# A change to a kernel

A Trainium2 kernel in raw Bass. Each change is traced through the code before it is run; then its result is given, and at the end why.

## The inputs

From the reference program:

~~~python
kernel_name = 'mk_seq_postln_d1_jaxref_r4_eec7fc'
_drawn_inputs = setup_inputs
def setup_inputs(seed: int=0):
    np.random.seed(seed)
    _w = jnp.asarray
    def _L0_attn_setup():
        import jax, jax.numpy as jnp
        import numpy as np
        B, T, C = (2, 512, 256)
        N_HEAD = 16
        HEAD_DIM = C // N_HEAD
        ATTN_MODE = 'local'
        LOCAL_ATTN_CTX = 64
        def build_mask(n, attn_mode, local_attn_ctx):
            i = jnp.arange(n)[:, None]
            j = jnp.arange(n)[None, :]
            causal = j <= i
            if attn_mode == 'all':
                return causal
            if attn_mode == 'local':
                return causal & (j >= i - local_attn_ctx)
            if attn_mode == 'strided':
                return causal & (j % local_attn_ctx == 0)
            raise ValueError(attn_mode)
        key = jax.random.key(seed)
        k1, k2, k3 = jax.random.split(key, 3)
        s = 0.02
        return {'x': jax.random.normal(k1, (B, T, C), dtype=jnp.float32), 'W_attn': jax.random.normal(k2, (C, 3 * C), dtype=jnp.float32) * s, 'b_attn': jnp.zeros((3 * C,), dtype=jnp.float32), 'W_proj': jax.random.normal(k3, (C, C), dtype=jnp.float32) * s, 'b_proj': jnp.zeros((C,), dtype=jnp.float32)}
    _L0_attn_in = _L0_attn_setup()
    def _L0_ffn_setup():
        import jax, jax.numpy as jnp
        import numpy as np
        LN_EPS = 1e-12
        key = jax.random.key(seed)
        ks = jax.random.split(key, 8)
        B, S, H, I, E = (4, 512, 256, 1024, 8)
        sH = 1.0 / np.sqrt(H)
        sI = 1.0 / np.sqrt(I)
        return {'hidden_states': jax.random.normal(ks[0], (B, S, H), dtype=jnp.float32), 'Wr': jax.random.uniform(ks[1], (E, H), jnp.float32, -sH, sH), 'W1': jax.random.uniform(ks[2], (E, H, I), jnp.float32, -sH, sH), 'b1': jax.random.uniform(ks[3], (E, I), jnp.float32, -sH, sH), 'Wo': jax.random.uniform(ks[4], (I, H), jnp.float32, -sI, sI), 'bo': jax.random.uniform(ks[5], (H,), jnp.float32, -sI, sI), 'gamma': jnp.ones((H,), jnp.float32), 'beta': jnp.zeros((H,), jnp.float32)}
    _L0_ffn_in = _L0_ffn_setup()
    _d = {'L0_attn_x': _L0_attn_in['x'], 'L0_attn_W_attn': _L0_attn_in['W_attn'], 'L0_attn_b_attn': _L0_attn_in['b_attn'], 'L0_attn_W_proj': _L0_attn_in['W_proj'], 'L0_attn_b_proj': _L0_attn_in['b_proj'], 'L0_ffn_Wr': _L0_ffn_in['Wr'], 'L0_ffn_W1': _L0_ffn_in['W1'], 'L0_ffn_b1': _L0_ffn_in['b1'], 'L0_ffn_Wo': _L0_ffn_in['Wo'], 'L0_ffn_bo': _L0_ffn_in['bo'], 'L0_ffn_gamma': _L0_ffn_in['gamma'], 'L0_ffn_beta': _L0_ffn_in['beta']}
    _x0 = _d['L0_attn_x']
    _d['L0_attn_x'] = jax.random.normal(jax.random.fold_in(jax.random.key(seed), 1), (2, 2048, 256), dtype=_x0.dtype)
    del _x0
    return _d
def setup_inputs(seed=0):
    import zlib
    import numpy as np
    out = dict(_drawn_inputs(seed))
    spreads = {'L0_attn_b_attn': (0.0, 0.1),
     'L0_attn_b_proj': (0.0, 0.1),
     'L0_ffn_gamma': (1.0, 0.2),
     'L0_ffn_beta': (0.0, 0.1)}
    factors = {'L0_attn_W_attn': 3.177, 'L0_ffn_b1': 8.0, 'L0_ffn_bo': 5.907}
    for name, (base, spread) in spreads.items():
        noise = np.random.default_rng([zlib.crc32(name.encode()), seed]).standard_normal(out[name].shape)
        drawn = base * np.exp(spread * noise) if base else spread * noise
        out[name] = jnp.asarray(drawn.astype(out[name].dtype))
    for name, factor in factors.items():
        out[name] = (out[name] * factor).astype(out[name].dtype)
    return out
~~~

## The kernel

This version passes the check below. Parts that the changes do not touch are left out, as marked.

~~~python
import concourse.bass as bass
from concourse import mybir
from contextlib import ExitStack
def attention_then_routed_ffn(
    nc: bass.Bass,
    x: bass.AP,
    w_attn: bass.AP,
    b_attn: bass.AP,
    w_proj: bass.AP,
    b_proj: bass.AP,
    w_router: bass.AP,
    w1: bass.AP,
# ... lines 13 to 18 left out
):
# ... lines 20 to 23 left out
    AX = mybir.AxisListType
    P = 128
    B, T, C = x.shape
    E, _, I = w1.shape
# ... lines 28 to 32 left out
    TILES = N // P
    SEQ = T // P
    CC = C // P
# ... lines 36 to 41 left out
    LEAD = 4
# ... lines 43 to 53 left out
    W_UP = 64.0
    W_DOWN = 1.0 / W_UP
# ... lines 56 to 61 left out
    UNITS = E * CC
# ... lines 63 to 69 left out
    def wait(eng, sem, count):
        if not isinstance(count, int) or count > 0:
            eng.wait_ge(sem, count)
    ctx = ExitStack()
    with ctx:
        def sb(name, shape, dt):
            return ctx.enter_context(nc.sbuf_tensor(name, shape, dt))
        def sem(name):
            return ctx.enter_context(nc.semaphore(name))
# ... lines 79 to 81 left out
        wp = [sb(f"wp_{s}", [P, CC, C + E], f16) for s in ("hi", "lo")]
# ... lines 83 to 85 left out
        wp_in = w1s[1][:, UNITS - 5, :].bitcast(f32).rearrange("p (k c) -> p k c", c=C)
        wpT = w1s[1][:, UNITS - 6, :].bitcast(f32).rearrange("p (c r) -> p c r", c=CC)
        bvT, bpT = (w1s[1][:, UNITS - 7, n * 2 * C:(n + 1) * 2 * C].bitcast(f32).rearrange("p (k t) -> p k t", k=CC)
# ... lines 89 to 93 left out
        bp = sb("bp", [P, C], f32)
# ... lines 95 to 97 left out
        wr_in = sb("wr_in", [E, C], f32)
        wr_mean = sb("wr_mean", [E, 1], f32)
        lb = sb("lb", [P, E], f32)
        wrT = sb("wrT", [P, CC, E], f32)
# ... lines 102 to 108 left out
        before = sb("before", [P, P], bf16)
# ... lines 110 to 144 left out
        lx = sb("lx", [P, 4, E], f32)
# ... lines 146 to 211 left out
        ps = ctx.enter_context(nc.psum_tensor("ps", [P, 8, 512], f32))
        def ps_x(t):
            return ps[:, 0 if t >= LEAD else 4 + t % 2, 0:CC * P].rearrange("p (k t) -> p k t", k=CC)
        def ps_qk(t):
            return ps[:, 6 if t < LEAD and t % 2 else 0, :].rearrange("p (w m t) -> p w m t", w=2, m=CC)
        ps_proj = ps[:, 1, 0:C + E]
        ps_v = ps[:, 1, 0:C + E]
        ps_s = [ps[:, k, :] for k in (2, 5, 2, 3)]
        ps_t = [ps[:, k, :] for k in (4, 5, 3, 4)]
        ps_num = ps[:, 6, 0:UNITS_T * BLK].rearrange("p (u q) -> p u q", u=UNITS_T)
        ps_den = ps[:, 6, 448:448 + BLK]
# ... lines 223 to 232 stand in the diff
        ps_sx = [ps[:, 6 + k, 0:CC * P].rearrange("p (k t) -> p k t", k=CC) for k in range(2)]
        qk_w_ld, v_w_ld, attn_w_ld = sem("qk_w_ld"), sem("v_w_ld"), sem("attn_w_ld")
        small_ld, ffn_w_ld = sem("small_ld"), sem("ffn_w_ld")
        xin_ld = [sem(f"xin_ld{k}") for k in range(3)]
        rows_st = [sem(f"rows_st{k}") for k in range(2)]
        qk_st = [sem(f"qk_st{k}") for k in range(2)]
# ... lines 239 to 244 left out
        consts_done, consts_step, masks_done, zeros_done, less_step = sem("consts_done"), sem("consts_step"), sem("masks_done"), sem("zeros_done"), sem("less_step")
# ... lines 246 to 248 left out
        whi_done, wlo_done, bqkl_done = sem("whi_done"), sem("wlo_done"), sem("bqkl_done")
        centre_step, turned_out, bias_done, lb_done = sem("centre_step"), sem("turned_out"), sem("bias_done"), sem("lb_done")
        setupT_done, setupT_out = sem("setupT_done"), sem("setupT_out")
        xT_done, xh_done, xl_done = sem("xT_done"), sem("xh_done"), sem("xl_done")
        qk_done, qkh_done, qkl_done = sem("qk_done"), sem("qkh_done"), sem("qkl_done")
        v_done, v_out = sem("v_done"), sem("v_out")
# ... lines 255 to 261 left out
        lx_done, lg_done = sem("lx_done"), sem("lg_done")
# ... lines 263 to 279 left out
        QK_LOADS, ATTN_LOADS, SMALL_LOADS, FFN_LOADS = 2, 3, 2, 4
        QK_STORES, ROW_STORES = 6, 3
        N_CONSTS = 1
        def apart(eng):
            eng.wait_ge(attn_w_ld, 16 * ATTN_LOADS)
        def a_tile(t):
            return 0 <= t < TILES
        def upto(t):
            return min(t + 1, TILES)
        FIRST, LAST = -LEAD, TILES + 2
        def unit(step):
            return step % CC, step // CC, 2 * (step % CC) + step // CC
        def stack_loads(g):
            return sum(4 + 2 * (n > 0) for n in range(g % 2, g + 1, 2))
        def turned(it):
            if it < 0:
                return range(min(it + LEAD + (it > FIRST), LEAD), min(it + LEAD + 2, LEAD))
# ... lines 297 to 315 left out
        def _(sp):
# ... lines 317 to 323 left out
            sp.dma_start(bv[:, :], b_attn[2 * C:3 * C].unsqueeze(0).broadcast_to([P, C])).then_inc(attn_w_ld, 16)
            sp.dma_start(wp_in, w_proj.rearrange("(k p) n -> p k n", p=P)).then_inc(attn_w_ld, 16)
            sp.dma_start(bp[:, :], b_proj.unsqueeze(0).broadcast_to([P, C])).then_inc(attn_w_ld, 16)
# ... lines 327 to 361 left out
            for it in range(FIRST, LAST + 1):
                m = it
                if a_tile(m):
                    sp.wait_ge(v_out, m + 1)
# ... lines 366 to 368 left out
                    if a_tile(m + 1):
# ... lines 370 to 372 left out
                if it % 2 == 0 and a_tile(it + 2):
# ... lines 374 to 376 left out
                if it % 2 == 1 and it > 0 and a_tile(it + 1):
                    stacks_end((it + 1) // 2)
                n = it + LEAD + 2
                if a_tile(n) and n > 2:
                    wait(sp, xT_done, n - 2)
                    wait(sp, y_done, n + 1 - XRING)
                    if 6 <= n < XRING:
                        sp.wait_ge(wlo_done, 2)
                    sp.dma_start(xin[n % XRING], x_rows[n]).then_inc(xin_ld[n % 3], 16)
                n = it + 1
                if a_tile(n):
# ... lines 388 to 390 left out
                if it == FIRST + 2:
# ... lines 392 to 400 left out
                if n % 2 == 1 and a_tile(n):
# ... lines 402 to 445 left out
        def _(pool):
            step = [0]
            def link(ins):
                step[0] += 1
                ins.then_inc(consts_step, 1)
                pool.wait_ge(consts_step, step[0])
# ... lines 452 to 459 left out
                link(nc.gpsimd.affine_select(
                    out=mask_w.rearrange("p (t k) -> p t k", k=P), in_=mask_w.rearrange("p (t k) -> p t k", k=P),
                    compare_op=ALU.is_ge, fill=MASKED, base=base, pattern=[[0, 2], [sign, P]], channel_multiplier=-sign))
            link(nc.gpsimd.memset(ident_w, 0.0))
            link(nc.gpsimd.affine_select(
                out=ident_w.rearrange("p (t k) -> p t k", k=BLK), in_=ident_w.rearrange("p (t k) -> p t k", k=BLK),
# ... lines 466 to 471 stand in the diff
                link(nc.gpsimd.tensor_copy(
                    last_rows[:, b, :, :, :],
                    mask_w[ALIGNED:P, 0:P].unsqueeze(1).unsqueeze(1).broadcast_to([P - ALIGNED, STRIPS, CC, P])))
                link(nc.gpsimd.affine_select(
                    out=last_rows[:, b, :, :, :], in_=last_rows[:, b, :, :, :], compare_op=ALU.not_equal, fill=-ONE,
                    base=ALIGNED - MROWS - STRIPS * b, pattern=[[-1, STRIPS], [-2 * STRIPS, CC], [0, P]],
# ... lines 478 to 531 left out
            count_up(second[:, :].rearrange("p (t h) -> p t h", h=2), [[0, MIXED], [HALF, 2]]).then_inc(consts_done, 1)
            pool.wait_ge(consts_done, N_CONSTS)
# ... lines 534 to 538 left out
            pool.wait_ge(attn_w_ld, 16 * ATTN_LOADS)
            for it in range(FIRST, LAST + 1):
                n = it - 3
                if a_tile(n):
# ... lines 543 to 551 left out
                if a_tile(n):
                    pool.wait_ge(mv_done, n + 1)
                    wait(pool, x1_done, n)
                    nc.gpsimd.tensor_tensor(less_mean[:, :], zero[:, :], meanvar[:, 0:1], ALU.subtract)
                    nc.gpsimd.tensor_tensor(veps[:, :], meanvar[:, 1:2], eps_outer[:, :], ALU.add)\
# ... lines 557 to 560 left out
                    nc.gpsimd.tensor_tensor(shift_by[:, :], less_mean[:, :], rstd[:, :], ALU.mult)\
                        .then_inc(shift_done, 1)
                n = it - 1
                if a_tile(n):
                    if n == 0:
                        pool.wait_ge(bias_done, 1)
                    pool.wait_ge(xT_done, n + 1)
                    nc.gpsimd.tensor_tensor(xin[n % XRING], xin[n % XRING], bp[:, :], ALU.add).then_inc(xrb_done, 1)
                n = it - 2
                if a_tile(n) and n >= 2:
                    wait(pool, disp_st[n % 2], 16 * (n // 2))
                    wait(pool, number_done, n - 2)
                    nc.gpsimd.tensor_tensor(row[n % 2][:, C:ROW], row[n % 2][:, C:ROW], two_tiles[:, :], ALU.add)\
                        .then_inc(number_done, 1)
                n = it - 1
                if a_tile(n):
# ... lines 577 to 580 left out
                    nc.gpsimd.tensor_tensor(attT[1][:, :, :], att[:, :, :], attT[0][:, :, :], ALU.subtract)\
                        .then_inc(al_done, 1)
            pool.wait_ge(ffn_w_ld, 16 * FFN_LOADS)
            def body3(j, p, load, up, down, norm, emit):
                if down:
# ... lines 586 to 588 left out
                    nc.gpsimd.tensor_tensor(x_past[p], xr[p].unsqueeze(1).broadcast_to([P, 2, C]), past_bias[:, :, :], ALU.add)\
                        .then_inc(x_past_done, 1)
                if norm:
                    pool.wait_ge(mva_done, j)
                    wait(pool, z_done, j - 1)
                    nc.gpsimd.tensor_tensor(ve_a[:, :], mv_a[:, 1:2], eps_ffn[:, :], ALU.add)\
# ... lines 595 to 606 left out
                if norm:
                    pool.wait_ge(mvb_done, j)
                    wait(pool, fin_done, j - 1)
                    nc.gpsimd.tensor_tensor(ve_b[:, :], mv_b[:, 1:2], eps_outer[:, :], ALU.add)\
# ... lines 611 to 616 left out
        def _(act):
            act.dma_start(wr_in[:, :], w_router).then_inc(small_ld, 16)
            act.dma_start(b1_in[:, :], b1.rearrange("e (k p) -> (e k) p", p=P)).then_inc(small_ld, 16)
            act.wait_ge(qk_w_ld, 16 * QK_LOADS)
            nc.scalar.activation(wa[0][:, :, 0:2 * C], wa_in[:, :, 0:2 * C], ACT.Copy, scale=W_UP).then_inc(whi_done, 1)
            act.wait_ge(bqk_clear, 1)
            nc.scalar.activation(bqk[0:1, :], bqk_in[:, :], ACT.Copy, scale=W_UP).then_inc(whi_done, 1)
            for it in range(FIRST, LAST + 1):
                def exps(step):
                    u = unit(step)[2]
                    if it == step == 0:
# ... lines 628 to 630 left out
                    act.wait_ge(st_done, 4 * it + step + 1)
                    wait(act, pv_done, 4 * it + step - 3)
                    nc.scalar.activation(probs[:, u, :, :, :], ps_t[step].rearrange("p (i e q) -> p i e q", i=STRIPS, e=2),
                                         ACT.Exp, scale=SCALE).then_inc(exp_done, 1)
                def maxima_rows(b):
                    q = qs[it // 2 % 2][ALIGNED:P, :, it % 2 * P + b * BLK:it % 2 * P + b * BLK + BLK]
                    nc.scalar.activation(q.rearrange("p (i h) n -> p i h n", i=STRIPS),
                                         ps_mx.rearrange("p e m n -> p (e m) n").unsqueeze(1)
                                         .broadcast_to([P - ALIGNED, STRIPS, 2 * CC, BLK]),
                                         ACT.Copy, scale=1.0 / ONE).then_inc(mxT_out, 1)
                new, sent = it + LEAD, it - 3
                for t in turned(it):
                    act.wait_ge(xT_done, t + 1)
                    wait(act, v_done, t - 3)
                    nc.scalar.activation(xT[t % 4][0][:, :, :], ps_x(t), ACT.Copy).then_inc(xh_done, 1)
                n = it - 1
                if a_tile(n):
                    piece, cols = n // 2, slice(n % 2 * I // 2, (n % 2 + 1) * I // 2)
                    act.wait_ge(w1_ld[n % 2], 16 * (n // 2 + 1))
                    nc.scalar.activation(w1s[0][:, piece, cols], w1_in[:, cols], ACT.Copy, scale=W_UP)\
                        .then_inc(w1h_done, 1)
                if a_tile(sent):
# ... lines 653 to 655 left out
                    nc.scalar.activation(row[sent % 2][:, 0:C], y[sent % 2][:, :], ACT.Identity, bias=shift_by[:, :], scale=rstd[:, :])\
                        .then_inc(x1_done, 1)
                if it == FIRST + 1:
                    act.wait_ge(v_w_ld, 16)
                    nc.scalar.activation(wa[0][:, :, 2 * C:3 * C], wa_in[:, :, 2 * C:3 * C], ACT.Copy, scale=W_UP)\
                        .then_inc(whi_done, 1)
                if it == FIRST + 2:
                    act.wait_ge(setupT_done, 1)
                    ps_wrT = ps[:, 1, 0:CC * E].rearrange("p (k e) -> p k e", k=CC)
# ... lines 665 to 675 stand in the diff
                        .then_inc(whi_done, 1)
                if a_tile(it + 1):
                    m = it + 1
                    act.wait_ge(v_done, m + 1)
                    if m == 0:
                        act.wait_ge(consts_done, N_CONSTS)
# ... lines 682 to 687 stand in the diff
                cur = a_tile(it)
                if cur:
                    act.wait_ge(mxT_done, it + 1)
                    maxima_rows(0)
                    maxima_rows(1)
                    exps(0)
                n = it - 1
                if a_tile(n):
                    act.wait_ge(rdenT_done, n + 1)
                    wait(act, att_done, n)
                    nc.scalar.activation(rdenT[:, :, :], ps_rden, ACT.Copy).then_inc(rdenT_out, 1)
                if a_tile(new):
                    act.wait_ge(qk_done, new + 1)
                    wait(act, qk_st[new // 2 % 2], 16 * QK_STORES * (new // 4))
                    nc.scalar.activation(qk[new // 2 % 2][0][:, :, :, new % 2 * P:new % 2 * P + P].rearrange("p w m t -> p (w m) t"),
                                         ps_qk(new).rearrange("p w m t -> p (w m) t"), ACT.Copy, scale=W_DOWN)\
                        .then_inc(qkh_done, 1)
                if it == FIRST + 1:
                    act.wait_ge(last_done, 1)
                    for e, t in ((0, 0), (0, 1), (1, 0), (1, 1)):
                        last = nc.scalar.activation(window_rows(0, 0, e, t), last_rows[:, 0, :, :, :], ACT.Copy)
                    last.then_inc(window_done[0], 1)
                if cur:
                    exps(1)
# ... lines 712 to 717 stand in the diff
                    wait(act, h_done, 2 * j + 2)
                    nc.scalar.activation(sT[p][0][:, :, :], ps_sx[p], ACT.Copy).then_inc(sh_done, 1)
                if up:
                    if j + 1 == TILES:
                        act.wait_ge(slots_known, 2)
                    owners = [act.value_load(expert[0:1, n:n + 1], min_val=0, max_val=E - 1) for n in entries(j + 1)]
                    width = P // len(owners)
                    wait(act, hl_done, 2 * j)
                    for half in range(2):
                        act.wait_ge(h_done, 2 * j + 3 + half)
                        ics = range(half * IC // 2, (half + 1) * IC // 2)
                        for ic in ics:
                            col = (ic % (IC // 2)) * P
                            for n, e in enumerate(owners):
                                last = nc.scalar.activation(
                                    g[1 - p][:, ic, n * width:(n + 1) * width],
                                    ps_h[1 - p][:, half, col + n * width:col + (n + 1) * width], ACT.Gelu,
                                    bias=b1T[:, bass.ds(e * IC + ic, 1)], scale=W_DOWN)
# ... lines 736 to 738 left out
                        nc.scalar.activation(h[1 - p][0][:, ics[0]:ics[-1] + 1, :],
                                             g[1 - p][:, ics[0]:ics[-1] + 1, :], ACT.Copy).then_inc(hh_done, 1)
# ... lines 741 to 744 left out
        def _(dve):
            dve.wait_ge(ident_done, 1)
            nc.vector.tensor_reduce(less[:, :], ident[:, 1:P:4], AX.X, ALU.add).then_inc(less_step, 1)
            dve.wait_ge(less_step, 1)
            nc.vector.tensor_scalar(less[:, :], less[:, :], -1.0, None, ALU.mult).then_inc(less_step, 1)
            dve.wait_ge(less_step, 2)
            nc.vector.memset(ks[0][0:ALIGNED, 0, :, 0:BLK], 0.0).then_inc(zeros_done, 1)
            dve.wait_ge(whi_done, 1)
            for k in range(CC):
# ... lines 754 to 765 stand in the diff
                        return
                    u = unit(step)[2]
                    dve.wait_ge(s_done, 4 * it + step + 1)
                    wait(dve, mxT_done, it - 1)
                    at = MROWS - ALIGNED + STRIPS * u
                    nc.vector.tensor_reduce(mx[it % 2][:, at:at + STRIPS],
                                            ps_s[step].rearrange("p (i k) -> p i k", k=P), AX.X, ALU.max)\
                        .then_inc(mx_done, 1)
                new, done, old = it + LEAD, it - 1, it - 2
                def router_x(m):
                    dve.wait_ge(v_out, m + 1)
                    wait(dve, lg_done, m - 3)
                    nc.vector.tensor_tensor(lx[:, m % 4, :], ps_v[:, C:C + E], lb[:, :], ALU.add).then_inc(lx_done, 1)
                maxima(0)
                maxima(1)
                for t in turned(it):
                    dve.wait_ge(xh_done, t + 1)
                    wait(dve, v_done, t - 3)
                    nc.vector.tensor_tensor(xT[t % 4][1][:, :, :], ps_x(t), xT[t % 4][0][:, :, :], ALU.subtract)\
                        .then_inc(xl_done, 1)
                if a_tile(old):
# ... lines 787 to 789 left out
                    nc.vector.scalar_tensor_tensor(y[old % 2][:, :], ps_proj[:, 0:C], W_DOWN, xin[old % XRING],
                                                   ALU.mult, ALU.add).then_inc(y_done, 1)
                    dve.wait_ge(lx_done, old + 1)
                    wait(dve, pick_done, old)
                    nc.vector.tensor_tensor(logits[:, :], ps_proj[:, C:C + E], lx[:, old % 4, :], ALU.add).then_inc(lg_done, 1)
                    dve.wait_ge(y_done, old + 1)
                    nc.vector.bn_stats(stats[:, :], y[old % 2][:, :]).then_inc(bn_done, 1)
                    apart(dve)
                    dve.wait_ge(bn_done, old + 1)
                    wait(dve, rstd_done, old)
                    nc.vector.bn_aggr(meanvar[:, :], stats[:, :]).then_inc(mv_done, 1)
                if it == FIRST:
# ... lines 802 to 809 stand in the diff
                    wait(dve, rdenp_done, done)
                    nc.vector.reciprocal(rden[:, :], ps_den).then_inc(rden_done, 1)
                    dve.wait_ge(rden_done, done + 1)
                    nc.vector.tensor_copy(rden_hi[:, :], rden[:, :]).then_inc(rdenh_done, 1)
# ... lines 814 to 820 stand in the diff
                    nc.vector.tensor_reduce(top[:, :], logits[:, :], AX.X, ALU.max).then_inc(top_done, 1)
                    dve.wait_ge(top_done, old + 1)
                    nc.vector.scalar_tensor_tensor(pick[:, :], logits[:, :], top[:, :], desc[:, :],
                                                   ALU.is_equal, ALU.mult).then_inc(pick_done, 1)
                    dve.wait_ge(pick_done, old + 1)
                    nc.vector.tensor_reduce(first[:, :], pick[:, :], AX.X, ALU.max).then_inc(first_done, 1)
# ... lines 827 to 830 left out
                if a_tile(done):
                    piece, cols = done // 2, slice(done % 2 * I // 2, (done % 2 + 1) * I // 2)
                    dve.wait_ge(w1h_done, done + 1)
                    nc.vector.scalar_tensor_tensor(w1s[1][:, piece, cols], w1_in[:, cols], W_UP,
                                                   w1s[0][:, piece, cols], ALU.mult, ALU.subtract)\
                        .then_inc(w1l_done, 1)
                if a_tile(old):
                    dve.wait_ge(rank_done, old + 1)
                    nc.vector.tensor_tensor(place[old % 2][:, :, :], ps_rank,
                                            place[1 - old % 2][:, 1:2, :].broadcast_to([P, 2, E]), ALU.add)\
# ... lines 841 to 843 left out
                    nc.vector.tensor_tensor(placed[:, :], place[old % 2][:, 0, :], onehot[:, :], ALU.mult)\
# ... lines 845 to 848 left out
                    nc.vector.tensor_reduce(slot_of[old % 2][:, :], placed[:, :], AX.X, ALU.max).then_inc(slot_done, 1)
                if a_tile(done):
                    dve.wait_ge(rdenT_out, done + 1)
                    wait(dve, al_done, done)
                    nc.vector.tensor_tensor(att[:, :, :], ps_num, rdenT[:, :, :], ALU.mult).then_inc(att_done, 1)
                if a_tile(new):
# ... lines 855 to 858 left out
                    nc.vector.scalar_tensor_tensor(lo, ps_qk(new).rearrange("p w m t -> p (w m) t"), W_DOWN, hi,
                                                   ALU.mult, ALU.subtract)\
                        .then_inc(qkl_done, 1)
                if it == FIRST + 1:
# ... lines 863 to 866 left out
                    dve.wait_ge(whi_done, 3)
                    for k in range(CC):
                        last = nc.vector.scalar_tensor_tensor(wa[1][:, k, 2 * C:3 * C], wa_in[:, k, 2 * C:3 * C], W_UP,
                                                              wa[0][:, k, 2 * C:3 * C], ALU.mult, ALU.subtract)
                    last.then_inc(wlo_done, 1)
                if it == FIRST + 2:
                    dve.wait_ge(setupT_out, 1)
                    nc.vector.scalar_tensor_tensor(wa[1][:, :, 3 * C:3 * C + E],
                                                   ps[:, 1, 0:CC * E].rearrange("p (k e) -> p k e", k=CC), W_UP,
                                                   wa[0][:, :, 3 * C:3 * C + E], ALU.mult, ALU.subtract).then_inc(wlo_done, 1)
# ... lines 877 to 896 stand in the diff
                                                   wo[0][:, wo_piece(it), :], ALU.mult, ALU.subtract).then_inc(wlo_done, 1)
            step = [0]
            def link(ins):
                step[0] += 1
                ins.then_inc(table_step, 1)
                dve.wait_ge(table_step, step[0])
            dve.wait_ge(place_done, TILES)
            nc.vector.tensor_copy(pad_at[:, :], next_slot[0:1, :]).then_inc(pads_known, 1)
            link(nc.vector.tensor_tensor(total[:, :], next_slot[0:1, :], region_at[:, :], ALU.subtract))
# ... lines 906 to 909 left out
            nc.vector.tensor_reduce(halves[:, :], over, AX.X, ALU.add)
            nc.vector.tensor_reduce(tiles_up[:, :], over[:, :, 0:2 * TILES:2], AX.X, ALU.add)
            link(nc.vector.tensor_reduce(count[:, 0:E], full_runs, AX.X, ALU.add))
            link(nc.vector.tensor_tensor(count[:, 2 * E:3 * E], halves[:, :], tiles_up[:, :], ALU.subtract))
            link(nc.vector.tensor_tensor(count[:, E:2 * E], count[:, 2 * E:3 * E], count[:, 0:E], ALU.subtract))
            link(nc.vector.tensor_tensor(count[:, 2 * E:3 * E], tiles_up[:, :], count[:, 2 * E:3 * E], ALU.subtract))
            nc.vector.scalar_tensor_tensor(
                begin[:, E:3 * E].rearrange("p (a e) -> p a e", a=2), count[:, 0:E].unsqueeze(1).broadcast_to([1, 2, E]),
                float(P), region_at[:, :].unsqueeze(1).broadcast_to([1, 2, E]), ALU.mult, ALU.add)
            link(nc.vector.tensor_tensor_scan(upto_s[:, 1:SOURCES + 1], ones_e[:, :], count[:, :], 0.0, ALU.mult, ALU.add))
            link(nc.vector.scalar_tensor_tensor(shift[:, :], upto_s[:, :], -float(P), begin[:, :], ALU.mult, ALU.add))
            nc.vector.tensor_tensor(skip[:, :], shift[:, 1:SOURCES + 1], shift[:, 0:SOURCES], ALU.subtract)
            def place_runs(number, passed, skips, a, b):
# ... lines 923 to 925 left out
                link(nc.vector.tensor_tensor(skips, passed, skip[:, :].unsqueeze(1).broadcast_to([1, n, SOURCES]), ALU.mult))
                link(nc.vector.tensor_reduce(offset[:, a:b], skips, AX.X, ALU.add))
                link(nc.vector.scalar_tensor_tensor(base_f[:, a:b], number, float(P), offset[:, a:b], ALU.mult, ALU.add))
            def name_experts(passed, a, b):
                link(nc.vector.tensor_reduce(expert_f[:, a:b], passed[:, :, 0:SOURCES - 1], AX.X, ALU.add))
                for n in (E, 2 * E):
                    link(nc.vector.scalar_tensor_tensor(expert_f[:, a:b], passed[:, :, n - 1], -float(E), expert_f[:, a:b],
                                                        ALU.mult, ALU.add))
# ... lines 934 to 937 left out
            link(nc.vector.tensor_scalar(cut[:, :], upto_s[:, 2 * E:2 * E + 1], -float(TILES), 0.0, ALU.add, ALU.max))
            nc.vector.tensor_scalar(cut2[:, :], cut[:, :], 2.0, float(TILES), ALU.mult, ALU.add)
            link(nc.vector.tensor_scalar(taken[:, :], half_up[:, :], cut[:, :], -1.0, ALU.min, ALU.mult))
            nc.vector.tensor_tensor(tail_no[:, :], half_no[:, :], taken[:, :], ALU.add)
            link(nc.vector.scalar_tensor_tensor(in_run[:, :], half_no[:, :], cut2[:, :], second[:, :], ALU.is_lt, ALU.mult))
            place_runs(tail_no[:, :], past_t, skipped_t, TILES, ENTRIES)
            link(nc.vector.tensor_tensor(base_f[:, TILES:ENTRIES], base_f[:, TILES:ENTRIES], in_run[:, :], ALU.add))
            nc.vector.tensor_copy(base[:, TILES:ENTRIES], base_f[:, TILES:ENTRIES]).then_inc(bases_known, 1)
            name_experts(past_t, TILES, ENTRIES)
            def body3(j, p, load, up, down, norm, emit):
                def split(t, buf, half):
# ... lines 949 to 951 left out
                    nc.vector.tensor_tensor(h[buf][1][:, a:b, :], g[buf][:, a:b, :], h[buf][0][:, a:b, :],
                                            ALU.subtract).then_inc(hl_done, 1)
                if norm:
# ... lines 955 to 957 left out
                    nc.vector.scalar_tensor_tensor(y2, ps_y[1 - p], W_DOWN, xbo[1 - p],
                                                   ALU.mult, ALU.add).then_inc(y2_done, 1)
# ... lines 960 to 967 left out
                if emit:
                    dve.wait_ge(rsb_done, j - 1)
                    wait(dve, out_st[p], 16 * ((j - 2) // 2))
                    nc.vector.tensor_scalar(fin[p], z, mv_b[:, 0:1], rs_b[:, :],
                                            ALU.subtract, ALU.mult).then_inc(fin_done, 1)
                if load:
                    dve.wait_ge(sh_done, j + 3)
                    wait(dve, h_done, 2 * j + 2)
                    nc.vector.tensor_tensor(sT[p][1][:, :, :], ps_sx[p], sT[p][0][:, :, :], ALU.subtract)\
                        .then_inc(sl_done, 1)
                if norm:
# ... lines 979 to 984 left out
                    nc.vector.scalar_tensor_tensor(ng, y2, mv_a[:, 0:1], gam[:, :],
                                                   ALU.subtract, ALU.mult).then_inc(ng_done, 1)
# ... lines 987 to 989 left out
                    nc.vector.scalar_tensor_tensor(z, ng, rs_a[:, :], xbe[1 - p],
                                                   ALU.mult, ALU.add).then_inc(z_done, 1)
# ... lines 992 to 1001 left out
        def _(pe):
            mm = nc.tensor.matmul
            def product(dst, left, right, start=True, stop=True):
                terms = [(l, r) for k in range(len(left)) for l, r in
                         ((left[k][0], right[k][0]), (left[k][1], right[k][0]), (left[k][0], right[k][1]))]
                for n, (l, r) in enumerate(terms):
                    last = mm(dst, l, r, start=start and n == 0, stop=stop and n == len(terms) - 1)
# ... lines 1009 to 1014 left out
            for it in range(FIRST, LAST + 1):
                def scores(step):
                    if not a_tile(it):
                        return
                    c, b, u = unit(step)
# ... lines 1020 to 1025 stand in the diff
                    if step in (1, 3):
                        wait(pe, exp_done, 4 * (it - 1) + (2 if step == 1 else 3))
                    if step == 2:
                        pe.wait_ge(mx_done, 4 * it + 1)
                    first = first_block(it, b)
                    if first:
                        mm(ps_s[step].rearrange("p (i k) -> p i k", i=STRIPS), ones_b[0:1, :],
                           shut[:, :].unsqueeze(1).broadcast_to([1, STRIPS, P]),
                           start=True, stop=False, skip_group_check=True)
                    for i in range(STRIPS):
                        for e in range(2):
                            last = mm(ps_s[step][BLK * e:BLK * e + BLK, i * P:(i + 1) * P],
# ... lines 1038 to 1041 left out
                def scores_t(step):
                    if not a_tile(it):
                        return
                    c, b, u = unit(step)
                    pe.wait_ge(mxT_out, 2 * it + b + 1)
                    if step in (0, 3):
                        wait(pe, exp_done, 4 * it + step // 3)
                    first = first_block(it, b)
                    if first:
                        mm(ps_t[step].rearrange("p (i q) -> p i q", i=STRIPS), shut[:, :],
                           ones_b[0:1, :].unsqueeze(1).broadcast_to([1, STRIPS, P]),
                           start=True, stop=False, skip_group_check=True)
                    for i in range(STRIPS):
                        for e in range(2):
                            at = i * P + e * BLK
                            last = mm(ps_t[step][:, at:at + BLK], keys(it, c, i, e, b), queries(it, c, i, e, b),
                                      start=i + e == 0 and not first, stop=i + e == STRIPS, skip_group_check=True)
                    last.then_inc(st_done, 1)
                done, old, new = it - 1, it - 2, it + LEAD
                def values(step):
                    if not a_tile(done):
                        return
                    c, b, u = unit(step)
                    pe.wait_ge(exp_done, 4 * done + step + 1)
                    if step == 0:
                        pe.wait_ge(vtop_ld[done % 2], 16 * (done // 2 + 1))
                        if done > 0:
                            pe.wait_ge(vlow_ld[done % 2], 16 * ((done + 1) // 2))
                        wait(pe, att_done, done)
                    v = (v_odd if b else v_even)[done % VRING]
                    for e in range(2):
                        for i in range(STRIPS):
                            mm(ps_num[32 * i:32 * i + 32, u, :], v[:, STRIPS * c + i, HD * e:HD * e + 2 * HD],
                               probs[:, u, i, e, :], start=step + e == 0, stop=e == 1,
                               tile_position=(0, 32 * i), skip_group_check=True)
                        for i in range(STRIPS):
                            last = mm(ps_den[32 * i:32 * i + 32, :], sel[:, 2 * u + e, :], probs[:, u, i, e, :],
                                      start=False, stop=step == UNITS_T - 1 and e == 1,
# ... lines 1080 to 1095 left out
                if a_tile(old):
                    pe.wait_ge(al_done, old + 1)
                    wait(pe, v_out, upto(it))
                    wait(pe, lx_done, upto(it))
                    wait(pe, place_done, old)
                    if old == 0:
                        pe.wait_ge(wlo_done, 4)
                    product(ps_proj, [tuple(attT[s][:, 2 * c:2 * c + 2, :].rearrange("p b q -> p (b q)") for s in range(2))
                                      for c in range(CC)],
                            [(wp[0][:, c, :], wp[1][:, c, :]) for c in range(CC)]).then_inc(proj_done, 1)
                scores(2)
                scores(3)
                values(2)
                values(3)
                if a_tile(it + 1):
                    m = it + 1
# ... lines 1112 to 1119 stand in the diff
                        last = nc.tensor.transpose(ps_mx[:, :, m, :], mx[it % 2][:, :], ident_b[:, :])
                    last.then_inc(mxT_done, 1)
                def queries_keys(ms):
                    if not a_tile(new):
                        return
                    if ms[0] == 0:
                        pe.wait_ge(xl_done, new + 1)
                        if it == FIRST:
                            pe.wait_ge(wlo_done, 1)
# ... lines 1129 to 1131 left out
                    for m in ms:
# ... lines 1133 to 1135 left out
                                [(xT[new % 4][0][:, k, :], xT[new % 4][1][:, k, :]) for k in range(CC)], stop=False)
                        if it == FIRST and m == 0:
                            pe.wait_ge(bqkl_done, 1)
                        last = mm(dst, bqk[:, cols], ones16[:, :], start=False, stop=True)
                    if ms[-1] == 2 * CC - 1:
                        last.then_inc(qk_done, 1)
# ... lines 1142 to 1147 stand in the diff
                            last = mm(ps_rden[r, u, :], spread[:, u, r], rden_parts[:, :], start=True, stop=True,
                                      tile_position=(0, 32 * i), skip_group_check=True)
                    last.then_inc(rdenT_done, 1)
                queries_keys((3,))
                if it == FIRST:
                    pe.wait_ge(small_ld, 16 * SMALL_LOADS)
                    pe.wait_ge(centre_step, 3)
                    for k in range(CC):
                        nc.tensor.transpose(ps[:, 1, k * E:(k + 1) * E], wr_in[:, k * P:(k + 1) * P], ident[0:E, 0:E])
                    nc.tensor.transpose(ps[:, 1, P:P + E * IC], b1_in[:, :], ident[0:E * IC, 0:E * IC])\
                        .then_inc(setupT_done, 1)
                if it == FIRST + 2:
                    pe.wait_ge(attn_w_ld, 16 * ATTN_LOADS)
                    for c in range(CC):
                        for k in range(CC):
                            nc.tensor.transpose(ps_wpT[:, c, k * P:(k + 1) * P], wp_in[:, k, c * P:(c + 1) * P], ident[:, :])
# ... lines 1164 to 1188 stand in the diff
                    pe.wait_ge(lx_done, upto(it + 1))
                    mm(ps_rank[:, 0, :], before[:, :], onehot[:, :], start=True, stop=True)
                    mm(ps_rank[:, 1, :], ones_b[:, :], onehot[:, :], start=True, stop=True).then_inc(rank_done, 1)
                scores_t(2)
                scores_t(3)
            TURNS, AHEAD = 17, 3
            def body3(j, p, load, up, down, norm, emit):
# ... lines 1196 to 1211 left out
                def output(first, last):
                    for n in range(first, last):
# ... lines 1214 to 1216 left out
                        ins = mm(ps_y[p], h[p][hs][:, ic, :], wo[ws][:, ic, :], start=n == 0, stop=n == 3 * IC - 1)
# ... lines 1218 to 1221 left out
                for ic in range(IC):
# ... lines 1223 to 1225 left out
                    for part in range(CC):
                        if up:
                            m, ks_in = (part, range(CC)) if len(owners) > 1 else (0, (part,))
                            at = slice(m * width, (m + 1) * width)
                            for k in ks_in:
                                for n, (ws, ss) in enumerate(((0, 0), (1, 0), (0, 1))):
                                    up_ins = mm(ps_h[1 - p][:, half, col + m * width:col + (m + 1) * width],
# ... lines 1233 to 1243 left out
            pe.wait_ge(wlo_done, 3 + WO_PIECES)
# ... lines 1245 to 1266 left out
~~~

## The check

Each version is built for the chip and then run in the instruction-level simulator with its race detector on. The run must end, and the outputs must be finite and agree with the reference within bounds. A version can fail by a data race, a semaphore race, a deadlock, NaN or inf, wrong values, a read of memory that it has not written, or a refusal by the build. The simulator fills memory that was never written with NaN and refuses most reads of bytes that still belong to an earlier tile.

## Change 1, to the kernel above

~~~diff
--- before.py
+++ after.py
@@ -223,10 +223,10 @@
         ps_rden = ps[:, 7, 0:UNITS_T * BLK].rearrange("p (u q) -> p u q", u=UNITS_T)
         ps_rank = ps[:, 1, 320:320 + 2 * E].rearrange("p (a e) -> p a e", a=2)
         ps_wpT = ps[:, 2, :].rearrange("p (c r) -> p c r", c=CC)
-        ps_bT = [ps[:, b, 0:C].rearrange("p (k t) -> p k t", k=CC) for b in (3, 2)]
-        ps_bp = ps[:, 3, C:2 * C]
-        ps_wr = ps[:, 7, 320:320 + CC * E].rearrange("p (k e) -> p k e", k=CC)
-        ps_lb = ps[:, 7, 384:384 + E]
+        ps_bT = [ps[:, b, 0:C].rearrange("p (k t) -> p k t", k=CC) for b in (3, 6)]
+        ps_bp = ps[:, 6, C:2 * C]
+        ps_wr = ps[:, 7, 0:CC * E].rearrange("p (k e) -> p k e", k=CC)
+        ps_lb = ps[:, 6, C:C + E]
         ps_mx = ps[0:P - ALIGNED, 2, 0:P].bitcast(bf16).rearrange("p (e m n) -> p e m n", e=2, m=CC)
         ps_h = [ps[:, 2 * k:2 * k + 2, :] for k in range(2)]
         ps_y = [ps[:, 4 + k, 0:C] for k in range(2)]
@@ -466,6 +466,7 @@
                 compare_op=ALU.not_equal, fill=ONE, base=0, pattern=[[0, 4], [-1, BLK]], channel_multiplier=1))
             nc.gpsimd.memset(zero[:, :], 0.0).then_inc(masks_done, 1)
             pool.wait_ge(masks_done, 1)
+            pool.wait_ge(wlo_done, 1)
             link(nc.gpsimd.affine_select(out=mask_w[ALIGNED:P, 0:P], in_=mask_w[ALIGNED:P, 0:P], compare_op=ALU.is_ge,
                                          fill=0.0, base=MROWS - ALIGNED - 1, pattern=[[0, P]], channel_multiplier=-1))
             for b in range(2):
@@ -665,11 +666,6 @@
                     nc.scalar.activation(wa[0][:, :, 3 * C:3 * C + E], ps_wrT, ACT.Copy, scale=W_UP)
                     nc.scalar.activation(wrT[:, :, :], ps_wrT, ACT.Copy)
                     nc.scalar.activation(b1T[:, :], ps[:, 1, P:P + E * IC], ACT.Copy).then_inc(setupT_out, 1)
-                if it == FIRST + 3:
-                    act.wait_ge(setupT_done, 3)
-                    nc.scalar.activation(wp[0][:, :, C:C + E], ps_wr, ACT.Copy, scale=W_UP)
-                    act.wait_ge(attn_w_ld, 16 * ATTN_LOADS)
-                    nc.scalar.activation(wp[0][:, :, 0:C], wp_in, ACT.Copy, scale=W_UP).then_inc(whi_done, 1)
                 if wo_piece(it):
                     act.wait_ge(ffn_w_ld, 16 * FFN_LOADS)
                     nc.scalar.activation(wo[0][:, wo_piece(it), :], wo_in[:, wo_piece(it), :], ACT.Copy, scale=W_UP)\
@@ -682,6 +678,8 @@
                     wait(act, pv_done, 4 * (m - VRING) + 4)
                     wait(act, vtop_ld[m % 2], 16 * ((m - VRING) // 2 + 1))
                     wait(act, vlow_ld[(m + 1) % 2], 16 * ((m - VRING) // 2 + 1))
+                    if m == 0:
+                        nc.scalar.activation(lx[:, 0, :], ps_v[:, C:C + E], ACT.Copy)
                     nc.scalar.activation(
                         v_odd[m % VRING][:, :, :].rearrange("p s (e d) -> p s e d", d=HD)[:, :, 0:3:2, :],
                         ps_v[:, 0:C].rearrange("p (s e d) -> p s e d", e=2, d=HD), ACT.Copy).then_inc(v_out, 1)
@@ -712,6 +710,11 @@
                 if cur:
                     exps(2)
                     exps(3)
+                if it == 0:
+                    act.wait_ge(setupT_done, 3)
+                    nc.scalar.activation(wp[0][:, :, C:C + E], ps_wr, ACT.Copy, scale=W_UP)
+                    act.wait_ge(attn_w_ld, 16 * ATTN_LOADS)
+                    nc.scalar.activation(wp[0][:, :, 0:C], wp_in, ACT.Copy, scale=W_UP).then_inc(whi_done, 1)
             def body3(j, p, load, up, down, norm, emit):
                 if load:
                     act.wait_ge(sT_done, j + 3)
@@ -754,12 +757,6 @@
                 last = nc.vector.scalar_tensor_tensor(wa[1][:, k, 0:2 * C], wa_in[:, k, 0:2 * C], W_UP, wa[0][:, k, 0:2 * C],
                                                       ALU.mult, ALU.subtract)
             last.then_inc(wlo_done, 1)
-            dve.wait_ge(small_ld, 16 * SMALL_LOADS)
-            nc.vector.tensor_reduce(wr_mean[:, :], wr_in[:, :], AX.X, ALU.add).then_inc(centre_step, 1)
-            dve.wait_ge(centre_step, 1)
-            nc.vector.tensor_scalar(wr_mean[:, :], wr_mean[:, :], 1.0 / C, None, ALU.mult).then_inc(centre_step, 1)
-            dve.wait_ge(centre_step, 2)
-            nc.vector.tensor_scalar(wr_in[:, :], wr_in[:, :], wr_mean[:, :], None, ALU.subtract).then_inc(centre_step, 1)
             for it in range(FIRST, LAST + 1):
                 def maxima(step):
                     if not a_tile(it):
@@ -802,8 +799,23 @@
                     dve.wait_ge(whi_done, 2)
                     nc.vector.scalar_tensor_tensor(bqk[32:33, :], bqk_in[:, :], W_UP, bqk[0:1, :],
                                                    ALU.mult, ALU.subtract).then_inc(bqkl_done, 1)
+                    dve.wait_ge(small_ld, 16 * SMALL_LOADS)
+                    nc.vector.tensor_reduce(wr_mean[:, :], wr_in[:, :], AX.X, ALU.add).then_inc(centre_step, 1)
+                    dve.wait_ge(centre_step, 1)
+                    nc.vector.tensor_scalar(wr_mean[:, :], wr_mean[:, :], 1.0 / C, None, ALU.mult).then_inc(centre_step, 1)
+                    dve.wait_ge(centre_step, 2)
+                    nc.vector.tensor_scalar(wr_in[:, :], wr_in[:, :], wr_mean[:, :], None, ALU.subtract).then_inc(centre_step, 1)
+                if it == 1:
+                    dve.wait_ge(whi_done, 4)
+                    nc.vector.scalar_tensor_tensor(wp[1][:, :, C:C + E], ps_wr, W_UP, wp[0][:, :, C:C + E],
+                                                   ALU.mult, ALU.subtract)
+                    nc.vector.scalar_tensor_tensor(wp[1][:, :, 0:C], wp_in, W_UP, wp[0][:, :, 0:C],
+                                                   ALU.mult, ALU.subtract).then_inc(wlo_done, 1)
                 maxima(2)
                 maxima(3)
+                if it == 0:
+                    dve.wait_ge(setupT_done, 3)
+                    nc.vector.tensor_tensor(bp[:, :], ps_bp, bp[:, :], ALU.add).then_inc(bias_done, 1)
                 if a_tile(done):
                     dve.wait_ge(pv_done, 4 * done + 4)
                     wait(dve, rdenT_done, done)
@@ -814,7 +826,7 @@
                     dve.wait_ge(rdenh_done, done + 1)
                     nc.vector.scalar_tensor_tensor(rden_parts[:, :], rden_hi[:, :], less[:, :], rden[:, :],
                                                    ALU.mult, ALU.add).then_inc(rdenp_done, 1)
-                if a_tile(it + 1) and it + 1 > 0:
+                if a_tile(it + 1) and it + 1 > 1:
                     router_x(it + 1)
                 if a_tile(old):
                     dve.wait_ge(lg_done, old + 1)
@@ -877,20 +889,15 @@
                     dve.wait_ge(setupT_done, 2)
                     nc.vector.tensor_copy(wpT, ps_wpT)
                     nc.vector.tensor_copy(bvT, ps_bT[0]).then_inc(turned_out, 1)
-                if it == FIRST + 3:
-                    dve.wait_ge(setupT_done, 3)
-                    nc.vector.tensor_tensor(bp[:, :], ps_bp, bp[:, :], ALU.add).then_inc(bias_done, 1)
-                    dve.wait_ge(whi_done, 4)
-                    nc.vector.scalar_tensor_tensor(wp[1][:, :, C:C + E], ps_wr, W_UP, wp[0][:, :, C:C + E],
-                                                   ALU.mult, ALU.subtract)
-                    nc.vector.scalar_tensor_tensor(wp[1][:, :, 0:C], wp_in, W_UP, wp[0][:, :, 0:C],
-                                                   ALU.mult, ALU.subtract).then_inc(wlo_done, 1)
+                if it == 0:
                     dve.wait_ge(setupT_done, 4)
                     nc.vector.tensor_copy(bpT, ps_bT[1]).then_inc(turned_out, 1)
                     dve.wait_ge(setupT_done, 5)
                     nc.vector.tensor_scalar(lb[:, :], ps_lb, W_UP, None, ALU.mult).then_inc(lb_done, 1)
                     dve.wait_ge(lb_done, 1)
-                    router_x(0)
+                    dve.wait_ge(v_out, 1)
+                    nc.vector.tensor_tensor(lx[:, 0, :], lx[:, 0, :], lb[:, :], ALU.add).then_inc(lx_done, 1)
+                    router_x(1)
                 if wo_piece(it):
                     dve.wait_ge(whi_done, 5 + it - WO_AT)
                     nc.vector.scalar_tensor_tensor(wo[1][:, wo_piece(it), :], wo_in[:, wo_piece(it), :], W_UP,
@@ -1020,6 +1027,8 @@
                     if step == 0:
                         pe.wait_ge(stack_ld[it // 2 % 2], 16 * stack_loads(it // 2))
                         wait(pe, mxT_out, 2 * it)
+                    if it == step == 0:
+                        pe.wait_ge(consts_done, N_CONSTS)
                     if it in (0, 2) and step == 0:
                         pe.wait_ge(rows_st[it // 2], 16 * ROW_STORES)
                         pe.wait_ge(window_done[it // 2], 2)
@@ -1112,8 +1121,20 @@
                     if m == 0:
                         pe.wait_ge(wlo_done, 3)
                     wait(pe, lg_done, old + 1)
+                    wait(pe, v_out, m)
+                    if m > 1:
+                        pe.wait_ge(lx_done, m)
                     product(ps_v, [(xT[m % 4][0][:, k, :], xT[m % 4][1][:, k, :]) for k in range(CC)],
                             [(wa[0][:, k, 2 * C:3 * C + E], wa[1][:, k, 2 * C:3 * C + E]) for k in range(CC)]).then_inc(v_done, 1)
+                if it == 0:
+                    pe.wait_ge(turned_out, 1)
+                    pe.wait_ge(setupT_out, 1)
+                    for k in range(CC):
+                        for c in range(CC):
+                            mm(ps_wr[:, k, :], wpT[:, c, k * P:(k + 1) * P], wrT[:, c, :], start=c == 0, stop=c == CC - 1)
+                    for k in range(CC):
+                        last = mm(ps_bp, bvT[:, k, :], wp_in[:, k, :], start=k == 0, stop=k == CC - 1)
+                    last.then_inc(setupT_done, 1)
                 if a_tile(it):
                     pe.wait_ge(mx_done, 4 * it + 4)
                     for m in range(CC):
@@ -1142,6 +1163,8 @@
                 queries_keys((0, 1, 2))
                 if a_tile(done):
                     pe.wait_ge(rdenp_done, done + 1)
+                    if done == 0:
+                        pe.wait_ge(wlo_done, 4)
                     for u in range(UNITS_T):
                         for i in range(STRIPS):
                             r = slice(32 * i, 32 * i + 32)
@@ -1164,25 +1187,18 @@
                     for k in range(CC):
                         last = nc.tensor.transpose(ps_bT[0][:, k, :], bv[:, k * P:(k + 1) * P], ident[:, :])
                     last.then_inc(setupT_done, 1)
-                if it == FIRST + 3:
-                    pe.wait_ge(turned_out, 1)
-                    pe.wait_ge(setupT_out, 1)
-                    for k in range(CC):
-                        for c in range(CC):
-                            mm(ps_wr[:, k, :], wpT[:, c, k * P:(k + 1) * P], wrT[:, c, :], start=c == 0, stop=c == CC - 1)
-                    for k in range(CC):
-                        last = mm(ps_bp, bvT[:, k, :], wp_in[:, k, :], start=k == 0, stop=k == CC - 1)
-                    last.then_inc(setupT_done, 1)
+                if it == 0:
                     pe.wait_ge(bias_done, 1)
                     for k in range(CC):
                         last = nc.tensor.transpose(ps_bT[1][:, k, :], bp[:, k * P:(k + 1) * P], ident[:, :])
                     last.then_inc(setupT_done, 1)
+                scores_t(0)
+                scores_t(1)
+                if it == 0:
                     pe.wait_ge(turned_out, 2)
                     for k in range(CC):
                         last = mm(ps_lb, bpT[:, k, :], wrT[:, k, :], start=k == 0, stop=k == CC - 1)
                     last.then_inc(setupT_done, 1)
-                scores_t(0)
-                scores_t(1)
                 if a_tile(old):
                     pe.wait_ge(onehot_done, old + 1)
                     pe.wait_ge(v_out, upto(it + 1))
~~~

### Trace

1. Hunks in the diff's order.
 - PSUM map: `ps_bT[1]` moves from bank 2 to bank 6, `ps_bp` from bank 3 to bank 6 columns 256-511, `ps_wr` to bank 7 columns 0-15, `ps_lb` to bank 6 columns 256-263.
 - Pool: new wait on `wlo_done` 1 before the `mask_w` select.
 - ACT: the `wp[0]` split moves from it=-1 to the end of it=0. `lx[:, 0, :]` is copied from `ps_v` at m=0.
 - DVE: `wr_mean` centring moves inside it=-4. The `wp[1]` split moves to it=1, the bias add to it=0, and the `bpT`, `lb`, `lx[0]`, `router_x(1)` run to the end of it=0.
 - PE: new waits on `consts_done`, `v_out` m, `lx_done` m and `wlo_done` 4. The `ps_wr`/`ps_bp`, `ps_bT[1]` and `ps_lb` groups move from it=-1 to it=0.

2. Pool wait. `wlo_done` 1 comes from DVE after `ident_done`, `zeros_done` and `whi_done` 1; ACT's first activation needs only `qk_w_ld`. The place where Pool raises `ident_done` is left out, so no cycle is shown.

3. Centring. DVE raises `centre_step` 1..3 inside it=-4, after `bqkl_done`. PE waits for 3 at the end of it=-4, after its query matmuls. DVE's block needs `whi_done` 2, which ACT raises before its loop. No cycle.

4. Does it=0 deadlock? PE: scores(0..3), needing `mx_done` 1 at step 2; product m=1 needs `v_out` 1, from ACT at it=-1; then `setupT_done` 3. DVE: maxima(0..3), wait 3, bias, `bias_done`. PE: mx transposes, queries, `bias_done`, `setupT_done` 4, scores_t(0). ACT: `maxima_rows`, exps(0) on `st_done` 1, then `qkh_done` 5. DVE's `qkl` for tile 4 follows, then `bpT`, `turned_out` 2. PE: `ps_lb`, `setupT_done` 5. DVE: `lb`, `v_out` 1, `lx[0]`, then `router_x(1)` on `v_out` 2, which ACT raised earlier in it=0. The chain runs through.

5. `ps_v` reuse. Product m=1 overwrites tile 0's logits at it=0. ACT copies them to `lx[:, 0, :]` before the instruction carrying `v_out`, and ACT is strict FIFO; PE has `wait(pe, v_out, m)`. For m=2 there is `pe.wait_ge(lx_done, m)`, so 2, raised by `router_x(1)`. `router_x(2)` runs at it=1, since the guard is now `it + 1 > 1`. Every tile is added once, and `lx_done` counts in order.

6. Counts. `whi_done` 4 is now raised at the end of it=0 and `wlo_done` 4 at it=1. The `wo` pieces wait for `5 + it - WO_AT`; WO_AT is left out, so an early piece cannot be judged. `wlo_done` 4 for `ps_proj` is waited at it=2, after DVE's it=1. Setup inputs in `w1s[1]` pieces 9, 10 and 11 (UNITS 16) are overwritten from done=18, long afterwards.

7. Bank 7. `ps_wr` is written at it=0 and read by ACT after `setupT_done` 3, then by DVE at it=1 after `whi_done` 4. `ps_rden` is first written at it=1 after the new `wlo_done` 4. Closed by that wait.

8. Bank 6 start. `ps_qk(3)` lived there at it=-1. PE reaches `ps_bp` at it=0 after scores(2)'s `mx_done` 1, and DVE does that reduction after its `qkl` for tile 3. Old contents are gone.

9. Banks 2 and 3, the waits that left with the it=-1 block. The old block began with `pe.wait_ge(turned_out, 1)` in it=-1, before any scores. It now runs at it=0 after scores(0..3). `ps_wpT` is all of bank 2; DVE reads it at the end of it=-2 with `nc.vector.tensor_copy(wpT, ps_wpT)`, and `turned_out` 1 follows. scores(0) at it=0 writes `ps_s[0]`, also all of bank 2. What orders them?
 - Its printed waits: `stack_ld[0]`, `mxT_out` 0 (none), `consts_done`, `rows_st[0]`, `window_done[0]`. `consts_done` is Pool's. ACT's `window_done` increment comes from it=-3; the other source is left out.
 - PE's it=-1 wait `wlo_done` 3 is raised just before the `wpT` copy on DVE, so it does not cover it.
 - `turned(-1)` is range(4, 4), empty, so `xl_done` 4 comes from DVE's it=-2, before the copy.
 - Pair 0's stack holds tiles 0 and 1, whose `qkl` was done at it=-4 and it=-3; SP's exact waits are left out.
 No printed line orders this read before the write. Bank 3 (`ps_bT[0]`, read for `bvT`) is first hit by scores(3), behind `mx_done` 1, so it closes.

10. Bank 6 end. DVE reads `ps_lb` after `setupT_done` 5. At it=1 PE's values(0) writes `ps_num` and `ps_den` in bank 6, all partitions. Its printed waits are `exp_done` 1 and `vtop_ld[0]`; scores(1) adds `exp_done` 2. ACT's exps(0) and exps(1) do not need `lb_done`. `mx_done` 5, which would imply the `lb` read, stands in scores(2). The driver lines for values(0) are left out; the visible tail places only values(2) and values(3) after scores(2). Columns differ (0-255 and 448-511 against 256-263), but the Trainium skill's page on PSUM says different addresses in one bank and quadrant still collide. This is a second pair without a printed order.

11. Operands. ACT reading PSUM into f32 `lx` and DVE reading one PSUM input with `wp_in` or `lb` in SBUF are legal. `bp` is added in place; Pool's `bias_done` wait precedes its use of `bp`.

12. Weighing. No deadlock, wrong count or unwritten read shows. The first fault met is bank 2: DVE's `wpT` copy against PE's scores(0), since the `turned_out` 1 wait moved behind the scores. The bank 6 `ps_lb` read against values(0) comes next. Both may be far apart in time, and some left-out SP or PE line could order them, so doubt remains. A data race is the forecast.

Verdict before the run: it fails with a data race (chance of passing: 39 in 100).

### Result

The version failed with a data race.

~~~text
PsumBankConflict: PSUM bank conflict (core 0): PE WRITE(ps) and the earlier DVE READ(ps) both use PSUM bank 2, partitions 0-31, and nothing orders them: the earlier instruction is DVE instruction #24 and engine PE is only synchronized with DVE instructions through #23.
Prior Instruction I-8471 : DVE TensorCopy wait:S[setupT_done]>=2 out=[dt.float32@w1_lo_set+5120:[[8192, 128], [1, 512]]] in=[dt.float32@ps_set+1024:[[4096, 128], [1, 512]]] 
Current Instruction I-12144 :  PE Matmult wait:S[window_done0]>=2 out=[dt.float32@ps_set+1024:[[4096, 128], [1, 512]]] in=[dt.bfloat16@shut_set:[[128, 1], [0, 4], [1, 128]], dt.bfloat16@ones_b_set:[[128, 1], [1, 128]]] start_tensor_calc=True stop_tensor_calc=False tile_size=(32, 128) tile_position=(0, 0) 
~~~

## Trying a fix

Step 9: DVE #24, I-8471, is the `wpT` copy; PE, synced through #23, writes bank 2 in I-12144, the `shut` matmul of `scores(0)`. PE needs `turned_out` 1 before it, and this also frees bank 3. Step 10's bank 6 pair needs `lb_done` 1 before `values(0)`.

~~~diff
--- before.py
+++ after.py
@@ -1030,4 +1030,5 @@
                     if it == step == 0:
                         pe.wait_ge(consts_done, N_CONSTS)
+                        pe.wait_ge(turned_out, 1)
                     if it in (0, 2) and step == 0:
                         pe.wait_ge(rows_st[it // 2], 16 * ROW_STORES)
@@ -1077,4 +1078,6 @@
                         if done > 0:
                             pe.wait_ge(vlow_ld[done % 2], 16 * ((done + 1) // 2))
+                        if done == 0:
+                            pe.wait_ge(lb_done, 1)
                         wait(pe, att_done, done)
                     v = (v_odd if b else v_even)[done % VRING]
~~~

DVE raises `turned_out` 1 in it=-2 from PE work already issued, and `lb_done` 1 in it=0 after `setupT_done` 5, so neither wait closes a cycle. Each stands before the first conflicting write to its bank. No count changes. The remaining risk is a fault hidden behind the first: `WO_AT`, the `w1s[1]` tenants and the Pool wait on `wlo_done` rest partly on left-out lines. Chance of passing: 77 in 100.

The patched version passed the check.

The run confirms that both banks are now ordered in the simulator; the patched version was not run on a chip. The patch cures the fault. It gives up PE's freedom to start `scores(0)` before the `bvT` copy and `values(0)` before the `lb` read. The later wait for `turned_out` 1 stays, now redundant. The `lb_done` wait was not tested alone, and its need rests partly on left-out driver lines, so it is not proven.

## Why change 1 failed

The rule is that two engines may not touch one PSUM bank in the same 32-partition quadrant unless a wait orders them. In the passing kernel PE waited `pe.wait_ge(turned_out, 1)` at it=-1, before any scores; the change moved that wait behind them. `turned_out` 1 covers the copy because it sits on the later DVE instruction and VectorE is strict FIFO.

On a chip (not run) PE could overwrite bank 2 during or before the copy; the Trainium skill's PSUM page says a collision raises an error and that colliding reads mostly get wrong data. The distance in the program may make it unlikely, but no printed line excludes it.

The trace in hindsight. Step 9 decided it: it listed the waits of `scores(0)`, saw `wlo_done` 3 raised too early on DVE, and named the copy and the write reported. Step 11 has a slip: it speaks of "one PSUM input with `wp_in`", but `ps_wr` is paired with `wp[0]`, and the instruction that takes `wp_in` with `wp[0]` has no PSUM input. The result settles step 9's doubt about unseen SP lines: none ordered the pair. Step 10's bank 6 pair rested partly on left-out driver lines. The patched version closes it with `pe.wait_ge(lb_done, 1)`; whether the version with only the bank 2 wait would have failed there was not run.

To carry over. When a setup block moves later past other users of a PSUM bank, list the waits at its head and check that each bank's next writer still meets them, or another wait that follows the last read.
